# A change to a kernel

A Trainium2 kernel in raw Bass. Each change is traced through the code before it is run; then its result is given, and at the end why.

## The inputs

From the reference program:

~~~python
kernel_name = 'mk_conv_seq_d1_conv_nchw256_r4_849ad8'
_drawn_inputs = setup_inputs
def setup_inputs(seed: int=0):
    np.random.seed(seed)
    _w = jnp.asarray
    def _rec_inputs():
        import jax
        import jax.numpy as jnp
        _gk = jax.random.key(seed)
        x = -0.0003957 + 1 * jax.random.normal(jax.random.fold_in(_gk, 1), (16, 64, 56, 56), jnp.float32)
        return x
    x = _rec_inputs()
    def _L0_conv_setup():
        import jax, jax.numpy as jnp
        import numpy as np
        EPS = 1e-05
        CG_GROUPS = 4
        CG_ALPHA = 2.0
        def conv3x3(x, w, stride=1):
            return jax.lax.conv_general_dilated(x, w, window_strides=(stride, stride), padding=((1, 1), (1, 1)), dimension_numbers=('NCHW', 'OIHW', 'NCHW'))
        def qconv_cg(x, w, theta):
            cin = x.shape[1]
            base = cin // CG_GROUPS
            yp = conv3x3(x[:, :base], w[:, :base])
            yr = conv3x3(x[:, base:], w[:, base:])
            d = jax.nn.sigmoid(CG_ALPHA * (yp - theta[None, :, None, None]))
            return yp + d * yr
        def bn(x, gamma, beta, mean, var):
            inv = gamma * jax.lax.rsqrt(var + EPS)
            return x * inv[None, :, None, None] + (beta - mean * inv)[None, :, None, None]
        key = jax.random.key(seed)
        k0, k1, k2 = jax.random.split(key, 3)
        C = 64
        x = jax.random.normal(k0, (16, C, 56, 56), jnp.float32)
        scale = 1.0 / np.sqrt(C * 9)
        w_a = jax.random.normal(k1, (C, C, 3, 3), jnp.float32) * scale
        w_b = jax.random.normal(k2, (C, C, 3, 3), jnp.float32) * scale
        z = jnp.zeros((C,), jnp.float32)
        o = jnp.ones((C,), jnp.float32)
        return dict(x=x, w_a=w_a, theta_a=z, gamma_a=o, beta_a=z, mean_a=z, var_a=o, w_b=w_b, theta_b=z, gamma_b=o, beta_b=z, mean_b=z, var_b=o)
    _L0_conv_all = _L0_conv_setup()
    _L0_conv_in = {k: v for k, v in _L0_conv_all.items() if k in ('w_a', 'theta_a', 'gamma_a', 'beta_a', 'mean_a', 'var_a', 'w_b', 'theta_b', 'gamma_b', 'beta_b', 'mean_b', 'var_b')}
    del _L0_conv_all
    return {'x': x, 'L0_conv_w_a': _L0_conv_in['w_a'], 'L0_conv_theta_a': _L0_conv_in['theta_a'], 'L0_conv_gamma_a': _L0_conv_in['gamma_a'], 'L0_conv_beta_a': _L0_conv_in['beta_a'], 'L0_conv_mean_a': _L0_conv_in['mean_a'], 'L0_conv_var_a': _L0_conv_in['var_a'], 'L0_conv_w_b': _L0_conv_in['w_b'], 'L0_conv_theta_b': _L0_conv_in['theta_b'], 'L0_conv_gamma_b': _L0_conv_in['gamma_b'], 'L0_conv_beta_b': _L0_conv_in['beta_b'], 'L0_conv_mean_b': _L0_conv_in['mean_b'], 'L0_conv_var_b': _L0_conv_in['var_b']}
def setup_inputs(seed=0):
    import zlib
    import numpy as np
    out = dict(_drawn_inputs(seed))
    spreads = {'L0_conv_theta_a': (0.0, 0.428),
     'L0_conv_gamma_a': (1.0, 0.2),
     'L0_conv_beta_a': (0.0, 0.1),
     'L0_conv_mean_a': (0.0, 0.1),
     'L0_conv_var_a': (1.0, 0.2),
     'L0_conv_theta_b': (0.0, 0.352),
     'L0_conv_gamma_b': (1.0, 0.2),
     'L0_conv_beta_b': (0.0, 0.1),
     'L0_conv_mean_b': (0.0, 0.1),
     'L0_conv_var_b': (1.0, 0.2)}
    factors = {}
    for name, (base, spread) in spreads.items():
        noise = np.random.default_rng([zlib.crc32(name.encode()), seed]).standard_normal(out[name].shape)
        drawn = base * np.exp(spread * noise) if base else spread * noise
        out[name] = jnp.asarray(drawn.astype(out[name].dtype))
    for name, factor in factors.items():
        out[name] = (out[name] * factor).astype(out[name].dtype)
    return out
~~~

## The kernel

This version passes the check below.

~~~python
from contextlib import ExitStack
import concourse.bass as bass
from concourse import mybir
ALU = mybir.AluOpType
ACT = mybir.ActivationFunctionType
F32 = mybir.dt.float32
F32R = mybir.dt.float32r
P = 128
EPS = 1e-5
ALPHA = 2.0
GROUPS = 4
TAPS = 3
BANK = 512
GR = 16
ROWS = 2 * GR
BLK, BLK_B = 8, 9
YR_BANKS, YP_BANKS = 5, 3
ROUND = 4
TURNS = ((0, 1, 2, 3), (0, 3, 2, 1), (1, 0, 3, 2), (2, 1, 0, 3))
OFFSET = (20, 0, 6, 12)
FIRST_GROUP = (1, 2, 3, 1)
LAST_GROUP = (3, 1, 2, 3)
XH_IMGS, X_IMGS, H_IMGS, OUT_IMGS, MIX = 4, 6, 4, 2, 4
MARGIN = 6
AHEAD = 4
def gated_conv_pair_kernel(nc, x, w_a, theta_a, gamma_a, beta_a, mean_a, var_a,
                           w_b, theta_b, gamma_b, beta_b, mean_b, var_b, out):
    B, C, H, W = x.shape
    assert C == GROUPS * GR and GROUPS * ROWS == P and B % 2 == 0
    SLOTS = H // 2
    XS = SLOTS + 1
    PITCH = W + 1
    HALF = BLK // 2
    HRING = H_IMGS * XS
    assert BLK_B * PITCH - 1 <= BANK and SLOTS == 3 * BLK + HALF and B % H_IMGS == 0
    A_PAIR = 7
    NA = B // 2 * A_PAIR
    b_blocks = [(ring * HRING + t, min(BLK_B, HRING - t))
                for ring in range(B // H_IMGS) for t in range(0, HRING, BLK_B)]
    NB = len(b_blocks)
    assert all(k >= BLK for t, k in b_blocks)
    def a_slots(n):
        pair, r = divmod(n, A_PAIR)
        if r == A_PAIR - 1:
            return [(2 * pair, 3 * BLK, HALF), (2 * pair + 1, 3 * BLK, HALF)]
        return [(2 * pair + r // 3, r % 3 * BLK, BLK)]
    def a_of(img, slot):
        return img // 2 * A_PAIR + (A_PAIR - 1 if slot >= 3 * BLK else img % 2 * 3 + slot // BLK)
    def a_needed(m):
        t, k = b_blocks[m]
        places = [divmod(t, XS) for t in range(t, t + k + 1) if t < B * XS]
        return max(a_of(img, s - 1) for img, s in places if s) + 1
    def b_pieces(m):
        t, n = b_blocks[m]
        col, cut = 0, []
        while n:
            k = min(n, X_IMGS * XS - t % (X_IMGS * XS), OUT_IMGS * XS - t % (OUT_IMGS * XS))
            cut.append((col, t, k))
            col, t, n = col + k * W, t + k, n - k
        return cut
    def b_done(img, slot=XS):
        return sum(t < XS * img + slot for t, k in b_blocks)
    order, place = [], {}
    for n in range(NA + NB):
        na = sum(kind == "a" for kind, m in order)
        nb = len(order) - na
        ready = nb < NB and na >= a_needed(nb) and place["a", a_needed(nb) - 1] + MARGIN <= n
        blk = ("b", nb) if na == NA or ready and order[-1][0] == "a" else ("a", na)
        place[blk] = n
        order.append(blk)
    TOTAL = len(order)
    assert TOTAL % ROUND == 0
    def visits(g, b):
        return b // ROUND * ROUND + TURNS[g].index(b % ROUND) + 1
    def group_before(g, b):
        if g in (0, FIRST_GROUP[b % ROUND]):
            return None
        return g - 1 if g > 1 else GROUPS - 1
    def slots_of(blk):
        kind, n = blk
        return b_blocks[n][1] if kind == "b" else BLK
    def leading(blk):
        return 0 if slots_of(blk) == BLK_B else 1
    CHUNKS = ((0, BLK + 1), (BLK + 1, 2 * BLK + 1), (2 * BLK + 1, XS))
    def chunk_of(n):
        pair, r = divmod(n, A_PAIR)
        return None if r == A_PAIR - 1 else (2 * pair + r // 3, r % 3)
    def chunks_needed(n):
        pair, r = divmod(n, A_PAIR)
        return 6 * pair + min(r + 1, 6)
    with ExitStack() as ctx:
        def sb(name, shape, dt=F32):
            return ctx.enter_context(nc.sbuf_tensor(name, shape, dt))
        def sem(name):
            return ctx.enter_context(nc.semaphore(name))
        x32 = sb("x32", [P, X_IMGS * XS, W])
        x_hi = sb("x_hi", [P, XH_IMGS, 1 + XS * PITCH + 1], F32R)
        x_lo = sb("x_lo", [P, XH_IMGS, 1 + XS * PITCH + 1], F32R)
        h_hi = sb("h_hi", [P, 1 + (HRING + 1) * PITCH + 1], F32R)
        h_lo = sb("h_lo", [P, 1 + (HRING + 1) * PITCH + 1], F32R)
        mix = sb("mix", [P, MIX, BLK_B * W])
        rows_out = sb("rows_out", [P, OUT_IMGS * XS, W])
        w_nat = [sb(f"w_nat{k}", [C, C, TAPS, TAPS]) for k in range(2)]
        w_pad = [sb(f"w_pad{k}", [C, TAPS + 1, TAPS, C, 2]) for k in range(2)]
        w_hi = [sb(f"w_hi{k}", [P, 2 * TAPS, P], F32R) for k in range(2)]
        w_lo = [sb(f"w_lo{k}", [P, 2 * TAPS, P], F32R) for k in range(2)]
        ident = sb("ident", [C, C])
        prm_rows = sb("prm_rows", [10, C])
        prm_dup = sb("prm_dup", [10, C, 2])
        prm = sb("prm", [P, 2, 5])
        veps = sb("veps", [P, 2])
        rvar = sb("rvar", [P, 2])
        rstd0 = sb("rstd0", [P, 2])
        sq = sb("sq", [P, 2])
        corr = sb("corr", [P, 2])
        rstd = sb("rstd", [P, 2])
        inv = sb("inv", [P, 2])
        mi = sb("mi", [P, 2])
        shift = sb("shift", [P, 2])
        gate_bias = sb("gate_bias", [P, 2])
        psum_flat = ctx.enter_context(nc.psum_tensor("acc", [P, 8 * BANK], F32))
        psum = psum_flat[:].rearrange("p (b n) -> p b n", n=BANK)
        w_landed = [sem(f"w_landed{c}") for c in "ab"]
        prm_landed = sem("prm_landed")
        ident_ready = sem("ident_ready")
        wpad_ready = sem("wpad_ready")
        wpad_odd_ready = sem("wpad_odd_ready")
        wt_ready = sem("wt_ready")
        whi_ready = sem("whi_ready")
        wlo_ready = sem("wlo_ready")
        prmdup_ready = sem("prmdup_ready")
        prmT_ready = sem("prmT_ready")
        rvar_ready = sem("rvar_ready")
        rstd0_ready = sem("rstd0_ready")
        prm_chain = sem("prm_chain")
        consts_ready = sem("consts_ready")
        xpads_zero = sem("xpads_zero")
        xcols_zero = sem("xcols_zero")
        hpads_zero = sem("hpads_zero")
        x_first = sem("x_first")
        x_landed = [sem(f"x_landed{n}") for n in range(X_IMGS)]
        xhi_ready = sem("xhi_ready")
        xlo_ready = sem("xlo_ready")
        visit_done = [sem(f"visit_done{g}") for g in range(GROUPS)]
        gate_ready = sem("gate_ready")
        gated_ready = sem("gated_ready")
        mixed_ready = sem("mixed_ready")
        h_ready = sem("h_ready")
        hhi_ready = sem("hhi_ready")
        hlo_ready = sem("hlo_ready")
        resid_ready = sem("resid_ready")
        out_ready = sem("out_ready")
        out_stored = [sem(f"out_stored{n}") for n in range(OUT_IMGS)]
        def slots(tile, t, k):
            return tile[:, 1 + t * PITCH:1 + (t + k) * PITCH].rearrange("p (s w) -> p s w", w=PITCH)
        def rows_of(bank, blk):
            first, k = bank * BANK, slots_of(blk)
            if leading(blk):
                at = psum_flat[:, first:first + k * PITCH]
            elif bank:
                at = psum_flat[:, first - 1:first - 1 + k * PITCH]
            else:
                return psum_flat[:, 0:k * PITCH].rearrange("p (s w) -> p s w", w=PITCH)[:, :, :W]
            return at.rearrange("p (s w) -> p s w", w=PITCH)[:, :, 1:]
        def yr_rows(b):
            return rows_of(b % YR_BANKS, order[b])
        def yp_rows(b):
            return rows_of(YR_BANKS + b % YP_BANKS, order[b])
        def mixed(b):
            return mix[:, b % MIX, 0:slots_of(order[b]) * W]
        def mix_rows(b):
            return mixed(b).rearrange("p (s w) -> p s w", w=W)
        def in_middle(tile, n):
            parts = a_slots(n)
            img, s, k = parts[0]
            t = (img % H_IMGS) * XS + 1 + s
            if len(parts) == 1:
                return slots(tile, t, k)[:, :, 1:1 + W]
            pair = slots(tile, (img % H_IMGS) * XS, 2 * XS).rearrange("p (i s) w -> p i s w", i=2)
            return pair[:, :, 1 + s:1 + s + k, 1:1 + W]
        def as_block(tile, n):
            if len(a_slots(n)) == 1:
                return tile.rearrange("p (s w) -> p s w", w=W)
            return tile.rearrange("p (i s w) -> p i s w", i=2, w=W)
        def x_chunk(img, c):
            s0, s1 = CHUNKS[c]
            t = (img % X_IMGS) * XS
            return x32[:, t + s0:t + s1, :]
        def split_chunk(tile, img, c):
            s0, s1 = CHUNKS[c]
            return slots(tile[:, img % XH_IMGS], s0, s1 - s0)[:, :, 1:1 + W]
        block = ctx.enter_context(nc.Block())
        x_rows = x.rearrange("b c (s q) w -> b q c s w", q=2)
        out_rows = out.rearrange("b c (s q) w -> b q c s w", q=2)
        def rows_at(tile, slot0, dram, img, q, s0, s1):
            if q == 0:
                lo, hi, back = max(s0, 1), s1, 1
            else:
                lo, hi, back = s0, min(s1, SLOTS), 0
            return tile[q:P:2, slot0 + lo:slot0 + hi, :], dram[img, 1 - q, :, lo - back:hi - back, :]
        def load_x(eng, img, s0, s1, done, parities=(0, 1)):
            for q in parities:
                to, src = rows_at(x32, (img % X_IMGS) * XS, x_rows, img, q, s0, s1)
                eng.dma_start(to, src).then_inc(done, 16)
        @block.sync
        def _(sp):
            def store(img, s0=0, s1=XS):
                sp.wait_ge(out_ready, b_done(img, s1))
                for q in range(2):
                    got, to = rows_at(rows_out, (img % OUT_IMGS) * XS, out_rows, img, q, s0, s1)
                    sp.dma_start(to, got).then_inc(out_stored[img % OUT_IMGS], 16)
            sp.dma_start(w_nat[0][:].rearrange("o i a b -> o (i a b)"),
                         w_a.rearrange("o i a b -> o (i a b)")).then_inc(w_landed[0], 16)
            sp.wait_ge(xpads_zero, 1)
            load_x(sp, 0, 0, BLK + 1, x_first, (0,))
            sp.dma_start(w_nat[1][:].rearrange("o i a b -> o (i a b)"),
                         w_b.rearrange("o i a b -> o (i a b)")).then_inc(w_landed[1], 16)
            load_x(sp, 0, BLK + 1, XS, x_landed[0])
            sp.wait_ge(xpads_zero, 2)
            for img in range(1, X_IMGS):
                load_x(sp, img, 0, XS, x_landed[img])
            for img in range(B):
                if img + X_IMGS < B:
                    sp.wait_ge(resid_ready, b_done(img))
                    load_x(sp, img + X_IMGS, 0, XS, x_landed[img % X_IMGS])
                if img < B - 1:
                    store(img)
            ends = [t + k - XS * (B - 1) for t, k in b_blocks[-4:]]
            for s0, s1 in zip([0] + ends, ends):
                store(B - 1, s0, s1)
            sp.wait_ge(out_stored[0], 32 * (B // OUT_IMGS))
            sp.wait_ge(out_stored[1], 32 * (B // OUT_IMGS + len(ends) - 1))
        @block.gpsimd
        def _(pool):
            nc.gpsimd.memset(ident[:], 0.0).then_inc(ident_ready, 1)
            pool.wait_ge(ident_ready, 1)
            nc.gpsimd.affine_select(out=ident[:], in_=ident[:], compare_op=ALU.not_equal, fill=1.0,
                                    base=0, pattern=[[-1, C]], channel_multiplier=1
                                    ).then_inc(ident_ready, 1)
            rows = [theta_a, gamma_a, beta_a, mean_a, var_a, theta_b, gamma_b, beta_b, mean_b, var_b]
            for n, v in enumerate(rows):
                pool.dma_start(prm_rows[n:n + 1, :], v.rearrange("(a c) -> a c", a=1)
                               ).then_inc(prm_landed, 16)
            for n, t in enumerate((h_hi, h_lo)):
                nc.gpsimd.memset(t[:, 0:1].bitcast(F32), 0.0)
                nc.gpsimd.memset(t[:, 1::PITCH].bitcast(F32), 0.0).then_inc(hpads_zero, 1)
                pool.wait_ge(hpads_zero, 2 * n + 1)
                nc.gpsimd.memset(slots(t, 0, HRING + 1)[:, 0:HRING + 1:XS, :].bitcast(F32), 0.0
                                 ).then_inc(hpads_zero, 1)
        @block.tensor
        def _(pe):
            def weights(k, bank):
                pe.wait_ge(wpad_ready, 3 * k + 3)
                pe.wait_ge(wpad_odd_ready, k + 1)
                for c in range(2):
                    for dx in range(TAPS):
                        tap = c * TAPS + dx
                        to = psum[:, bank + tap // 4, tap % 4 * P:(tap % 4 + 1) * P]
                        to = to.rearrange("p (c q) -> p q c", q=2)
                        for mq in range(2):
                            last = pe.transpose(
                                to[:, mq], w_pad[k][:, 2 * c - mq + 1, dx].rearrange("o i q -> o (i q)"),
                                ident[:])
                last.then_inc(wt_ready, 1)
            pe.wait_ge(ident_ready, 2)
            weights(0, 6)
            def moving(blk, part, c, dx, g):
                kind, n = blk
                rows = slice(g * ROWS, (g + 1) * ROWS)
                back = 1 - leading(blk)
                if kind == "a":
                    tile = (x_hi, x_lo)[part]
                    parts = a_slots(n)
                    img, s, k = parts[0]
                    at = back + (s + c) * PITCH + dx
                    if len(parts) == 1:
                        return tile[rows, img % XH_IMGS, at:at + k * PITCH]
                    return tile[rows, img % XH_IMGS:img % XH_IMGS + 2, at:at + k * PITCH]
                t, k = b_blocks[n]
                at = back + (t % HRING + c) * PITCH + dx
                return (h_hi, h_lo)[part][rows, at:at + k * PITCH - back]
            def sums(bank, blk):
                kind, n = blk
                to = psum[:, bank, 0:slots_of(blk) * PITCH - 1 + leading(blk)]
                if kind == "a" and len(a_slots(n)) == 2:
                    return to.rearrange("p (i w) -> p i w", i=2)
                return to
            UNITS = 2 * TAPS * 3
            def unit(g, b, u):
                kind, n = blk = order[b]
                k = 0 if kind == "a" else 1
                kind3, tap = divmod(u, 2 * TAPS)
                part, w = ((0, w_hi[k]), (0, w_lo[k]), (1, w_hi[k]))[kind3]
                c, dx = divmod(tap, TAPS)
                bank = YR_BANKS + b % YP_BANKS if g == 0 else b % YR_BANKS
                alone = g == 0
                return pe.matmul(sums(bank, blk), w[g * ROWS:(g + 1) * ROWS, tap],
                                 moving(blk, part, c, dx, g),
                                 start=(u == 0 and (alone or g == FIRST_GROUP[b % ROUND])),
                                 stop=(u == UNITS - 1 and (alone or g == LAST_GROUP[b % ROUND])))
            for step in range(UNITS * TOTAL + max(OFFSET)):
                if step == 13:
                    pe.wait_ge(wlo_ready, 2)
                    weights(1, 6)
                if step == 16:
                    pe.wait_ge(prmdup_ready, 2)
                    pe.transpose(psum[:, 5, 0:10], prm_dup[:].rearrange("n c q -> n (c q)"),
                                 ident[0:10, 0:10]).then_inc(prmT_ready, 1)
                for g in (1, 2, 3, 0):
                    if not 0 <= step - OFFSET[g] < UNITS * TOTAL:
                        continue
                    visit, u = divmod(step - OFFSET[g], UNITS)
                    b = visit // ROUND * ROUND + TURNS[g][visit % ROUND]
                    kind, n = order[b]
                    if u == 0 and g == FIRST_GROUP[b % ROUND]:
                        if kind == "a":
                            pe.wait_ge(xhi_ready, chunks_needed(n))
                            if n == 0:
                                pe.wait_ge(whi_ready, 1)
                        else:
                            pe.wait_ge(hhi_ready, a_needed(n))
                            if n == 0:
                                pe.wait_ge(hpads_zero, 4)
                        if b >= YR_BANKS:
                            pe.wait_ge(gated_ready, b - YR_BANKS + 1)
                    if b == 0 and g == 1 and u == 4:
                        pe.wait_ge(whi_ready, 2)
                    if b == 0 and g == 1 and u == 2 * TAPS:
                        pe.wait_ge(wlo_ready, 2)
                    if u == 4 * TAPS and g == FIRST_GROUP[b % ROUND]:
                        if kind == "a":
                            pe.wait_ge(xlo_ready, chunks_needed(n))
                        else:
                            pe.wait_ge(hlo_ready, a_needed(n))
                    if u == 0 and group_before(g, b):
                        pe.wait_ge(visit_done[group_before(g, b)], visits(group_before(g, b), b))
                    if g == 0 and u == 0 and b >= YP_BANKS:
                        pe.wait_ge(mixed_ready, b - YP_BANKS + 1)
                    if g == 0 and u == 0 and b == 0:
                        pe.wait_ge(rvar_ready, 1)
                    if g == 0 and u == 0 and b == 1:
                        pe.wait_ge(whi_ready, 4)
                        pe.wait_ge(wlo_ready, 4)
                    mm = unit(g, b, u)
                    if u == UNITS - 1:
                        mm.then_inc(visit_done[g], 1)
        @block.scalar
        def _(act):
            def weights_hi(k, bank):
                act.wait_ge(wt_ready, k + 1)
                for lo, hi in ((0, 4), (4, 6)):
                    nc.scalar.activation(w_hi[k][:, lo:hi].rearrange("p t m -> p (t m)"),
                                         psum[:, bank + lo // 4, 0:(hi - lo) * P], ACT.Copy
                                         ).then_inc(whi_ready, 1)
            def weights_odd(k):
                act.wait_ge(w_landed[k], 16)
                nc.scalar.activation(w_pad[k][:, 0:3, :, :, 1], w_nat[k][:].rearrange("o i a b -> o a b i"),
                                     ACT.Copy).then_inc(wpad_odd_ready, 1)
            def split_hi(img, c):
                if img == 0 and c == 0:
                    act.wait_ge(x_first, 32)
                elif c == (1 if img == 0 else 0):
                    act.wait_ge(x_landed[img % X_IMGS], 32 * (img // X_IMGS + 1))
                nc.scalar.activation(split_chunk(x_hi, img, c), x_chunk(img, c), ACT.Copy
                                     ).then_inc(xhi_ready, 1)
            act.wait_ge(xpads_zero, 1)
            load_x(nc.scalar, 0, 0, BLK + 1, x_first, (1,))
            weights_odd(0)
            act.wait_ge(xcols_zero, 1)
            split_hi(0, 0)
            weights_hi(0, 6)
            weights_odd(1)
            for n in range(1, AHEAD):
                split_hi(*chunk_of(n))
            weights_hi(1, 6)
            act.wait_ge(rvar_ready, 2)
            nc.scalar.activation(rstd0[:], rvar[:], ACT.Sqrt).then_inc(rstd0_ready, 1)
            act.wait_ge(consts_ready, 1)
            def gate(b):
                kind, n = order[b]
                k = 0 if kind == "a" else 1
                act.wait_ge(visit_done[0], visits(0, b))
                if b >= MIX:
                    was, m = order[b - MIX]
                    if was == "a":
                        act.wait_ge(hlo_ready, m + 1)
                    else:
                        act.wait_ge(resid_ready, m + 1)
                nc.scalar.activation(mix_rows(b), yp_rows(b), ACT.Sigmoid, scale=ALPHA,
                                     bias=gate_bias[:, k:k + 1]).then_inc(gate_ready, 1)
            def finish(b):
                kind, n = order[b]
                if kind == "a":
                    act.wait_ge(mixed_ready, b + 1)
                    nc.scalar.activation(mixed(b), mixed(b), ACT.Relu, scale=inv[:, 0:1],
                                         bias=shift[:, 0:1]).then_inc(h_ready, 1)
                    if n == 0:
                        act.wait_ge(hpads_zero, 4)
                    act.wait_ge(h_ready, n + 1)
                    nc.scalar.activation(in_middle(h_hi, n), as_block(mixed(b), n), ACT.Copy
                                         ).then_inc(hhi_ready, 1)
                    return
                act.wait_ge(resid_ready, n + 1)
                for col, t, s in b_pieces(n):
                    at = t % (OUT_IMGS * XS)
                    rows = rows_out[:, at:at + s, :]
                    last = nc.scalar.activation(rows, rows, ACT.Relu, bias=shift[:, 1:2])
                last.then_inc(out_ready, 1)
            def split_ahead(b):
                kind, n = order[b]
                if kind == "a" and n + AHEAD < NA and chunk_of(n + AHEAD):
                    split_hi(*chunk_of(n + AHEAD))
            for b in range(0, TOTAL, ROUND):
                gate(b)
                split_ahead(b)
                gate(b + 1)
                split_ahead(b + 1)
                finish(b)
                gate(b + 2)
                finish(b + 1)
                finish(b + 2)
                split_ahead(b + 2)
                gate(b + 3)
                finish(b + 3)
                split_ahead(b + 3)
        @block.vector
        def _(dve):
            def zero_x_pads(lo, hi):
                pads = x32[:, lo * XS:hi * XS].rearrange("p (i s) w -> p i s w", s=XS)
                nc.vector.memset(pads[:, :, 0:XS:XS - 1, :], 0.0).then_inc(xpads_zero, 1)
            zero_x_pads(0, 1)
            zero_x_pads(1, X_IMGS)
            for t in (x_hi, x_lo):
                nc.vector.memset(t[:, :, 0].bitcast(F32), 0.0)
                last = nc.vector.memset(t[:, :, 1::PITCH].bitcast(F32), 0.0)
            last.then_inc(xcols_zero, 1)
            def weights_even(k):
                for q in range(2):
                    nc.vector.memset(w_pad[k][:, TAPS * q, :, :, q], 0.0).then_inc(wpad_ready, 1)
                dve.wait_ge(w_landed[k], 16)
                nc.vector.tensor_copy(w_pad[k][:, 1:4, :, :, 0], w_nat[k][:].rearrange("o i a b -> o a b i")
                                      ).then_inc(wpad_ready, 1)
            weights_even(0)
            def weights_lo(k, bank):
                dve.wait_ge(whi_ready, 2 * k + 2)
                for lo, hi in ((0, 4), (4, 6)):
                    part = w_hi[k][:, lo:hi].rearrange("p t m -> p (t m)")
                    nc.vector.tensor_tensor(w_lo[k][:, lo:hi].rearrange("p t m -> p (t m)"),
                                            psum[:, bank + lo // 4, 0:(hi - lo) * P], part.bitcast(F32),
                                            ALU.subtract).then_inc(wlo_ready, 1)
            chain = [0]
            def link(ins):
                chain[0] += 1
                ins.then_inc(prm_chain, 1)
                dve.wait_ge(prm_chain, chain[0])
            def batch_norms():
                dve.wait_ge(prmT_ready, 1)
                nc.vector.tensor_copy(prm[:].rearrange("p k n -> p (k n)"), psum[:, 5, 0:10]
                                      ).then_inc(rvar_ready, 1)
                dve.wait_ge(rvar_ready, 1)
                theta, gamma, beta, mean, var = (prm[:, :, n] for n in range(5))
                link(nc.vector.tensor_scalar(veps[:], var, EPS, None, ALU.add))
                nc.vector.reciprocal(rvar[:], veps[:]).then_inc(rvar_ready, 1)
                dve.wait_ge(rstd0_ready, 1)
                link(nc.vector.tensor_tensor(sq[:], rstd0[:], rstd0[:], ALU.mult))
                link(nc.vector.tensor_tensor(corr[:], sq[:], veps[:], ALU.mult))
                link(nc.vector.tensor_scalar(corr[:], corr[:], -0.5, 1.5, ALU.mult, ALU.add))
                link(nc.vector.tensor_tensor(rstd[:], rstd0[:], corr[:], ALU.mult))
                link(nc.vector.tensor_tensor(inv[:], gamma, rstd[:], ALU.mult))
                link(nc.vector.tensor_tensor(mi[:], mean, inv[:], ALU.mult))
                link(nc.vector.tensor_tensor(shift[:], beta, mi[:], ALU.subtract))
                nc.vector.tensor_scalar(gate_bias[:], theta, -ALPHA, None, ALU.mult
                                        ).then_inc(consts_ready, 1)
            split = [0]
            def split_lo(img, c):
                split[0] += 1
                dve.wait_ge(xhi_ready, split[0])
                nc.vector.tensor_tensor(split_chunk(x_lo, img, c), x_chunk(img, c),
                                        split_chunk(x_hi, img, c).bitcast(F32), ALU.subtract
                                        ).then_inc(xlo_ready, 1)
            weights_even(1)
            weights_lo(0, 6)
            split_lo(0, 0)
            dve.wait_ge(prm_landed, 160)
            for q in range(2):
                nc.vector.tensor_copy(prm_dup[:, :, q], prm_rows[:]).then_inc(prmdup_ready, 1)
            for n in range(1, AHEAD):
                split_lo(*chunk_of(n))
            weights_lo(1, 6)
            batch_norms()
            def mix_sums(b):
                dve.wait_ge(gate_ready, b + 1)
                last = LAST_GROUP[b % ROUND]
                dve.wait_ge(visit_done[last], visits(last, b))
                nc.vector.tensor_tensor(mix_rows(b), mix_rows(b), yr_rows(b), ALU.mult).then_inc(gated_ready, 1)
                dve.wait_ge(gated_ready, b + 1)
                nc.vector.tensor_tensor(mix_rows(b), mix_rows(b), yp_rows(b), ALU.add).then_inc(mixed_ready, 1)
                if order[b][0] == "b":
                    residual(b)
            def residual(b):
                n, m = order[b][1], mixed(b)
                dve.wait_ge(mixed_ready, b + 1)
                for col, t, s in b_pieces(n):
                    img = t // XS
                    if img >= OUT_IMGS:
                        dve.wait_ge(out_stored[img % OUT_IMGS], 32 * (img // OUT_IMGS))
                    if (t + s - 1) // XS >= OUT_IMGS and (t + s - 1) // XS != img:
                        nxt = (t + s - 1) // XS
                        dve.wait_ge(out_stored[nxt % OUT_IMGS], 32 * (nxt // OUT_IMGS))
                    at, xt = t % (OUT_IMGS * XS), t % (X_IMGS * XS)
                    last = nc.vector.scalar_tensor_tensor(
                        rows_out[:, at:at + s, :].rearrange("p s w -> p (s w)"),
                        m[:, col:col + s * W], inv[:, 1:2],
                        x32[:, xt:xt + s, :].rearrange("p s w -> p (s w)"), ALU.mult, ALU.add)
                last.then_inc(resid_ready, 1)
            def low_parts(b):
                kind, n = order[b]
                if kind == "b":
                    return
                dve.wait_ge(hhi_ready, n + 1)
                nc.vector.tensor_tensor(in_middle(h_lo, n), as_block(mixed(b), n),
                                        in_middle(h_hi, n).bitcast(F32), ALU.subtract
                                        ).then_inc(hlo_ready, 1)
            def split_ahead(b):
                kind, n = order[b]
                if kind == "a" and n + AHEAD < NA and chunk_of(n + AHEAD):
                    split_lo(*chunk_of(n + AHEAD))
            for b in range(0, TOTAL, ROUND):
                split_ahead(b)
                mix_sums(b)
                split_ahead(b + 1)
                mix_sums(b + 1)
                low_parts(b)
                mix_sums(b + 2)
                low_parts(b + 1)
                low_parts(b + 2)
                split_ahead(b + 2)
                mix_sums(b + 3)
                low_parts(b + 3)
                split_ahead(b + 3)
_PARAMS = [f"L0_conv_{n}_{c}" for c in "ab" for n in ("w", "theta", "gamma", "beta", "mean", "var")]
_INS = ["x"] + _PARAMS
def kernel(**inputs):
    import numpy as _np
    import concourse.bacc as _bacc
    from concourse import mybir as _mybir
    from concourse.bass_utils import run_bass_kernel_spmd as _run
    nc = _bacc.Bacc("TRN2", target_bir_lowering=False, num_devices=1)
    arrays, args = {}, []
    for name in _INS:
        a = _np.ascontiguousarray(inputs[name])
        arrays[f"in_{name}_dram"] = a
        args.append(nc.dram_tensor(f"in_{name}_dram", a.shape, _mybir.dt.from_np(a.dtype), kind="ExternalInput").ap())
    shape = inputs["x"].shape
    args.append(nc.dram_tensor("out_0_dram", shape, _mybir.dt.from_np(_np.dtype("float32")), kind="ExternalOutput").ap())
    gated_conv_pair_kernel(nc, *args)
    r = _run(nc, [arrays], core_ids=[0])
    return r.results[0]["out_0_dram"]
~~~

## The check

Each version is built for the chip and then run in the instruction-level simulator with its race detector on. The run must end, and the outputs must be finite and agree with the reference within bounds. A version can fail by a data race, a semaphore race, a deadlock, NaN or inf, wrong values, a read of memory that it has not written, or a refusal by the build. The simulator fills memory that was never written with NaN and refuses most reads of bytes that still belong to an earlier tile.

## Change 1, to the kernel above

~~~diff
--- before.py
+++ after.py
@@ -21,8 +21,8 @@
 FIRST_GROUP = (1, 2, 3, 1)
 LAST_GROUP = (3, 1, 2, 3)
 XH_IMGS, X_IMGS, H_IMGS, OUT_IMGS, MIX = 4, 6, 4, 2, 4
-MARGIN = 6
-AHEAD = 4
+MARGIN = 8
+AHEAD, SOON = 6, 4
 def gated_conv_pair_kernel(nc, x, w_a, theta_a, gamma_a, beta_a, mean_a, var_a,
                            w_b, theta_b, gamma_b, beta_b, mean_b, var_b, out):
     B, C, H, W = x.shape
@@ -370,11 +370,13 @@
             split_hi(0, 0)
             weights_hi(0, 6)
             weights_odd(1)
-            for n in range(1, AHEAD):
+            for n in range(1, SOON):
                 split_hi(*chunk_of(n))
             weights_hi(1, 6)
             act.wait_ge(rvar_ready, 2)
             nc.scalar.activation(rstd0[:], rvar[:], ACT.Sqrt).then_inc(rstd0_ready, 1)
+            for n in range(SOON, AHEAD):
+                split_hi(*chunk_of(n))
             act.wait_ge(consts_ready, 1)
             def gate(b):
                 kind, n = order[b]
@@ -484,10 +486,12 @@
             dve.wait_ge(prm_landed, 160)
             for q in range(2):
                 nc.vector.tensor_copy(prm_dup[:, :, q], prm_rows[:]).then_inc(prmdup_ready, 1)
-            for n in range(1, AHEAD):
+            for n in range(1, SOON):
                 split_lo(*chunk_of(n))
             weights_lo(1, 6)
             batch_norms()
+            for n in range(SOON, AHEAD):
+                split_lo(*chunk_of(n))
             def mix_sums(b):
                 dve.wait_ge(gate_ready, b + 1)
                 last = LAST_GROUP[b % ROUND]
~~~

### Trace

1. Diff by hunk.
 - `MARGIN` goes from 6 to 8. It alters `order` and `place`, hence the bank, mix slot and turn of later blocks.
 - `AHEAD` goes from 4 to 6, with a new `SOON = 4`. `split_ahead` now touches `x_hi`/`x_lo` chunk n+6.
 - ACT prologue: chunks 1..3 stay, and chunks 4 and 5 come after `rstd0_ready`.
 - DVE prologue: chunks 1..3 stay, and chunks 4 and 5 come after `batch_norms()`.

2. New order. With HRING 116, `a_needed` for b0..b12 is 2,3,7,7,5,7,8,9,10,14,12,13,14. The loop gives a0..a8 at 0..8, b0 at 9, a9 at 10, b1 at 11, a10 at 12. b2 needs place[a6]+8 = 14, so a11 sits at 13 and b2 at 14. Then a12 is at 15, b3 at 16, a15 at 21, b6 at 22. Later a_n is at 2n-9 and b_m at 2m+10. b35 (a41 at 73, 81 > 80) slips to 81, and b41 (a48 at 86) to 94. a55 lands at 99 and b44..b51 fill 100..107. TOTAL stays 56+52 = 108, a multiple of 4.

3. Does chunk order still match the counts? `chunk_of(4)` = (1,1), `chunk_of(5)` = (1,2), `chunk_of(6)` is None, and n=1 then splits a7's chunk (2,0). The sequence has no gap or repeat, so `chunks_needed` and `split[0]` agree. (1,1) has no `x_landed` wait of its own, but (1,0), chunk 3, already waited on `x_landed[1]` on ACT.

4. Prologue cycle? ACT waits `rvar_ready` 2, issues Sqrt, then two splits, then waits `consts_ready`. DVE's `batch_norms` needs `rstd0_ready`, which precedes those splits, and its split_lo waits for xhi 5 and 6 afterwards. PE reaches `prmT_ready` at step 16 needing at most three hi chunks; its first request for chunk 5 is at step 72. No loop.

5. Are `x_hi`/`x_lo` overwritten while PE still reads? Ring 4: img 4 chunk 0 is a14's, now split at a8, place 8, after `gate(8)`. Its old readers are a0 and a1; even a6, img 0's last reader, is at place 6. Chunk 2 of img 4 is split at a10, place 12. `gate(8)` waits `visit_done[0]` for 8: PE has passed step 18·8+37 = 181, and group 3, offset 12, has finished visits 0..8, hence every turn of places 0..7. The Trainium skill's TensorE page says matmuls complete in program order. Later the gap is wider: pair 4's first split is at a22 (35), with a13 at 17. DVE's x_lo write follows `xhi_ready`, so it inherits this order.

6. Later b blocks: does an a block overwrite h that b still reads? No direct wait exists, so places decide. a17 (25) writes ring slots 30..37, read by b3 (16) and b4 (18). a20 (31) against b6 (22); a24 (39) against b10 (30); a31 (53) against b17 (44); a52 (93) against b36 (83). The tightest is 7, a17 with b4. `finish(25)` follows `mixed_ready`, which follows `gate_ready`, which follows group 0's visit 25; round 16..19 is complete for all groups. Closed, h_lo as well.

7. Longer lookahead against x32's six-image ring: can ACT wait for a load that needs its own later work? Img 6 is split at a15 (21) and needs `resid_ready` 4, so b3 at 16, an earlier round. Img 7: a18 (27), b6 (22). Img 8: a22 (35), b9 (28). Img 10: a29 (49), b16 (42). Img 11: a32 (55), b19 (48). Img 15: a46 (82), b32 (74). Each needed b is in an earlier round; SP's intervening stores wait only on `finish` of such blocks, and `out_stored` for b9 needs stores 0 and 1 (b6 at 22).

8. b after a, on PE: places 8 apart, while turns start at most three visits early. At the tail, where `na == NA` skips the margin, b48 at 104 needs a55 at 99. Its first visit begins at step 1872, and a55's group 0 ends by 1819, so PE issues the producer first.

9. Other effects: `mix` slot reuse waits on hlo or resid of place b-4, and PSUM waits index by place, so they follow the reorder. RAW on h goes by `hhi_ready`/`hlo_ready` counts. x32 is reloaded only after `resid_ready`, and DVE's earlier split_lo precedes that on its queue, itself after split_hi.

10. Forecast: the riskiest access is a17 writing h slots read by b4, closed by the chain `visit_done[0]` → `gate_ready` → `mixed_ready` seven places later. No fault was found; the version should pass.

Verdict before the run: it passes the check (chance of passing: 90 in 100).

### Result

The version passed the check. It also gave the right result on a Trainium2 chip.

## Why change 1 passed

A near version deadlocked:

~~~text
DeadlockException: Deadlock detected!
simulate(): machine quiescent with 9 timeline(s) still parked — deadlock:
  Core 0: ACT waits for PE, PE waits for ACT.
  Core 0: ACT is stuck at I-8687 (Activation, kernel.py:389): visit_done0 (Sem127) is 3 and must be >= 4. PE I-578 (Matmult, kernel.py:297) would add 1, but comes 8 instructions after I-569, where PE is stuck; 104 more instructions would add to it.
  Core 0: PE is stuck at I-569 (EventSemaphore, just before kernel.py:297): xhi_ready (Sem125) is 6 and must be >= 7. ACT I-8693 (Activation, kernel.py:364) would add 1, but comes 3 instructions after I-8687, where ACT is stuck; 41 more instructions would add to it.
[cut]
~~~

From that version to this one:

~~~diff
--- before.py
+++ after.py
@@ -23,5 +23,5 @@
 XH_IMGS, X_IMGS, H_IMGS, OUT_IMGS, MIX = 4, 6, 4, 2, 4
 MARGIN = 8
-AHEAD = 4
+AHEAD, SOON = 6, 4
 def gated_conv_pair_kernel(nc, x, w_a, theta_a, gamma_a, beta_a, mean_a, var_a,
                            w_b, theta_b, gamma_b, beta_b, mean_b, var_b, out):
@@ -371,9 +371,11 @@
             weights_hi(0, 6)
             weights_odd(1)
-            for n in range(1, AHEAD):
+            for n in range(1, SOON):
                 split_hi(*chunk_of(n))
             weights_hi(1, 6)
             act.wait_ge(rvar_ready, 2)
             nc.scalar.activation(rstd0[:], rvar[:], ACT.Sqrt).then_inc(rstd0_ready, 1)
+            for n in range(SOON, AHEAD):
+                split_hi(*chunk_of(n))
             act.wait_ge(consts_ready, 1)
             def gate(b):
@@ -485,8 +487,10 @@
             for q in range(2):
                 nc.vector.tensor_copy(prm_dup[:, :, q], prm_rows[:]).then_inc(prmdup_ready, 1)
-            for n in range(1, AHEAD):
+            for n in range(1, SOON):
                 split_lo(*chunk_of(n))
             weights_lo(1, 6)
             batch_norms()
+            for n in range(SOON, AHEAD):
+                split_lo(*chunk_of(n))
             def mix_sums(b):
                 dve.wait_ge(gate_ready, b + 1)
~~~

The riskiest place is PE's first request for a7's x chunk. With `MARGIN = 8` nine a blocks open the order, so a7 sits at place 7. Group 1 visits it sixth (`TURNS[1]` is `(0, 3, 2, 1)`), at step 5·18 = 90, and waits `xhi_ready` for `chunks_needed(7)` = 7. Group 0's fourth `visit_done[0]` increment comes only at step 20 + 71 = 91.

In the near version `AHEAD = 4`: chunks 0 to 5 are split by `split_ahead(1)`, a2 gives `chunk_of(6)`, which is None, and the seventh split belongs to a3, after `gate(3)`. That gate waits `visits(0, 3)` = 4. The message shows exactly this: `visit_done0` 3 of 4 on ACT, `xhi_ready` 6 of 7 on PE, each increment behind the other's wait.

With `AHEAD, SOON = 6, 4`, `for n in range(SOON, AHEAD)` splits chunks 4 and 5 in ACT's prologue, and a1 splits the seventh chunk right after `gate(1)`, which needs only two visits, complete at step 55. In the kernel before the change `MARGIN = 6` put b0 at place 7 and a7 at place 8, requested at step 144. The rule, from code and message: an in-order queue must not wait for an increment that the other queue issues only behind a wait on the first queue's later work.

The trace in hindsight. The forecast was right. Step 3 decided it in part: "n=1 then splits a7's chunk (2,0)" is the fact that removes the cycle, but PE's request at step 90 was not set against `gate(3)`; step 4 stopped at "first request for chunk 5 is at step 72". Counted from 0, as the trace counts chunks, step 72 is a4's request for chunk 4; chunk 5 is first requested at step 78. Step 5 has two false counts. "`gate(8)` waits `visit_done[0]` for 8": `visits(0, 8)` is 9, which does end at the step 181 given. "Later the gap is wider: pair 4's first split is at a22 (35), with a13 at 17": pair 4 reuses pair 2's slots, whose last reader is a20 at 31, a gap of 4, still wider than the 2 places between a6 and a8; `gate(35)` orders it. Step 2 also misplaces the first slip: b28 needs a34 at 59, and 59 + 8 = 67 is past 66, so b28 moves to 67. From there a_n is at 2n-10 and b_m at 2m+11, so a41 is at 72, b35 reaches 81 without a slip of its own, and step 7's b32 is at 75, not 74, still in an earlier round than a46 at 82. The pass settles the h and x32 reuse doubts of steps 6 and 7 for this order.

To carry over. When a change reorders blocks across two in-order queues, find the step of each first request for a prefetched chunk and check that the increment it needs does not lie behind a wait on later work of the requesting queue; look especially at indices where the prefetch skips a turn.
